# A change to a kernel

A Trainium2 kernel in raw Bass. Each change is traced through the code before it is run; then its result is given, and at the end why.

## The inputs

From the reference program:

~~~python
kernel_name = 'mk_gnn_ffn_d1_gnn_r8_6ff0ff'
~~~

The reference program's inputs, by name, type and shape:

~~~text
x: float32 [6250, 512]
src: int32 [100000]
dst: int32 [100000]
edge_attr_8: float32 [100000, 8]
L0_gnn_W: float32 [512, 512]
L0_gnn_b: float32 [512]
L0_gnn_w_att_src: float32 [8, 64]
L0_gnn_w_att_dst: float32 [8, 64]
L0_ffn_Wa: float32 [3, 160, 160]
L0_ffn_ba: float32 [3, 160]
L0_ffn_Ws: float32 [3, 160, 160]
L0_ffn_bs: float32 [3, 160]
~~~

## The kernel

This version passes the check below. Parts that the changes do not touch are left out, as marked.

~~~python
import math
from contextlib import ExitStack
import concourse.bass as bass
import numpy as np
from concourse import mybir
F32 = mybir.dt.float32
I32 = mybir.dt.int32
BF16 = mybir.dt.bfloat16
ALU = mybir.AluOpType
ACT = mybir.ActivationFunctionType
AX = mybir.AxisListType.X
P = 128
N, D, HEADS, E = 6250, 512, 8, 100000
# ... lines 14 to 17 left out
NODES = NODE_TILES * P
ROWS = NODES + P
NOWHERE = NODES
DC = D // P
HALF = D // 2 + HEADS // 2
ROW = 2 * HALF
GROUP = 7
GROUP_EDGES = P * GROUP
GROUPS = -(-E // GROUP_EDGES)
EDGE_TILES = GROUPS * GROUP
SLOTS = 6
EARLY_GROUPS = 2
# ... lines 30 to 42 stand in the diff
SAFE_WIDTH = 64.0
GE = 160
REM = GE - P
# ... lines 46 to 48 left out
OPS_AT = 16
PAIRS = OPS_AT + 18
COMBOS = [(0, 0), (0, 1), (1, 0), (1, 1)]
OUTS = 6
CHUNK = 4
CHUNKS = NODE_TILES // CHUNK
# ... lines 55 to 86 left out
def wait_alone(eng, semaphore, value, went_on):
    eng.wait_ge(semaphore, value)
    eng.sem_inc(went_on, 1)
# ... lines 90 to 93 left out
def split3(vector, wait, d, whole, hi, mid, lo, rest):
    vector.tensor_copy(hi, whole).then_inc(d["hi"], 1)
    wait(d["hi"], 1)
    vector.tensor_tensor(rest, whole, hi, ALU.subtract).then_inc(d["rest"], 1)
# ... lines 98 to 102 left out
    vector.tensor_copy(lo, rest).then_inc(d["lo"], 1)
def gather_group(pool, t, keep, g, freed=None):
    for j in range(GROUP):
        if freed is not None:
            freed(j)
        pool.indirect_dma_start(
            out=keep["gathered"][:, g % SLOTS, j, :], out_offset=None, in_=t["h"][:, :],
            in_offset=bass.IndirectOffsetOnAxis(ap=keep["src"][:, g, j:j + 1], axis=0)
        ).then_inc(keep["s_g"][g % SLOTS], 16)
def project(nc, top, banks, t, keep):
    with ExitStack() as ctx:
        def sb(name, shape, dt=F32):
            return ctx.enter_context(nc.sbuf_tensor(name, shape, dt))
        def sem(name):
            return top.enter_context(nc.semaphore(name))
# ... lines 118 to 130 left out
        zeros = sb("zeros", [P, ROW])
# ... lines 132 to 146 left out
        spread = sb("spread", [P, SPREAD])
        early = sb("early", [P, 2 * HEADS])
        late = sb("late", [P, 2 * HEADS])
# ... lines 150 to 155 left out
        rel = keep["rel"][:, :].rearrange("p (g j) -> p g j", j=GROUP)
        bases = keep["bases"]
        s_wt = sem("wt_loaded")
        s_bias, s_both, s_ident = sem("bias_loaded"), sem("w_both_loaded"), sem("ident_loaded")
        s_edges, s_dist, s_nodes = sem("edge_arrays_loaded"), sem("dist_loaded"), sem("node_no_loaded")
        s_w1, s_mlp = sem("w1_loaded"), sem("mlp_weights_loaded")
        s_part, s_zero, s_eps = sem("part_set"), sem("zeros_set"), sem("eps_set")
        s_ztab = sem("zeros_stored")
        s_x = [sem(f"x_loaded{i}") for i in range(X)]
        s_xT = [sem(f"xT_loaded{i}") for i in range(X)]
        s_out = [sem(f"hrow_stored{i}") for i in range(R)]
        s_ptab = [sem(f"parts_stored{i}") for i in range(2)]
        names = "mean wc centre squares std rstd h pre leak row prod esrc edst kept split chain turn reach w1".split()
        d = {k: sem("pro_" + k) for k in names}
# ... lines 170 to 172 left out
        with nc.Block() as block:
            @block.sync
            def _(sp):
# ... lines 176 to 196 left out
                sp.dma_start(w_both[:, :, :], t["w_both"]).then_inc(s_both, 16)
                load(2)
                sp.dma_start(keep["ident"][:, :], t["ident"]).then_inc(s_ident, 16)
# ... lines 200 to 205 stand in the diff
                    if u >= 3:
                        store(u - 3)
                    if u >= 5 and (u - 5) % BATCH == BATCH - 1:
                        store_parts((u - 5) // BATCH)
                    if u == 2:
                        for name in ("src", "dst"):
# ... lines 212 to 220 stand in the diff
                    if u == 6 + DIST_PIECES:
                        sp.dma_start(w1_raw[:, :, :], t["w1"]).then_inc(s_w1, 16)
                        sp.dma_start(w1_pick[:, :], t["w1_pick"]).then_inc(s_w1, 16)
# ... lines 224 to 226 left out
                        for name in ("b2", "b3", "countdown", "fold"):
                            sp.dma_start(keep[name][:, :], t[name]).then_inc(s_mlp, 16)
                        sp.dma_start(keep["digits"][:, :, :], t["digits"]).then_inc(s_mlp, 16)
# ... lines 230 to 237 stand in the diff
            def _(pool):
                nc.gpsimd.memset(part[:, :], 1.0 / D).then_inc(s_part, 1)
                nc.gpsimd.memset(eps[:, :], EPS).then_inc(s_eps, 1)
                nc.gpsimd.memset(zeros[:, :], 0.0).then_inc(s_zero, 1)
# ... lines 242 to 245 left out
                for n in range(NODE_TILES):
# ... lines 247 to 249 left out
                    pool.wait_ge(d["row"], n + 1)
                    for w in range(2):
# ... lines 252 to 258 stand in the diff
                    gather_group(pool, t, keep, g)
            @block.vector
            def _(dve):
# ... lines 262 to 264 left out
                def scale(n):
# ... lines 266 to 270 left out
                    nc.vector.scalar_tensor_tensor(
                        row_halves(hrow[:, n % R, :]), ps_h[n % B].rearrange("p (a d) -> p a d", a=2), rstd[:, n % X, :],
                        bias[:, :].rearrange("p (a d) -> p a d", a=2), ALU.mult, ALU.add).then_inc(d["pre"], 1)
# ... lines 274 to 278 left out
                def heads(n):
# ... lines 280 to 283 left out
                    nc.vector.tensor_reduce(keep["edst"][:, n * HEADS:(n + 1) * HEADS],
                                            prod[:, n % 2, 1, :].rearrange("p (h d) -> p h d", h=HEADS), AX,
                                            ALU.add).then_inc(d["edst"], 1)
                def split(b):
                    whole = keep["edst"][:, b * BATCH * HEADS:(b + 1) * BATCH * HEADS].rearrange("p (n h) -> p n h", h=HEADS)
                    hi, mid, lo = (parts3[:, b % 2, :, i, :] for i in range(3))
# ... lines 290 to 293 left out
                    nc.vector.tensor_copy(hi, whole).then_inc(d["split"], 1)
                    dve.wait_ge(d["split"], 5 * b + 1)
                    nc.vector.tensor_tensor(left, whole, hi, ALU.subtract).then_inc(d["split"], 1)
# ... lines 297 to 301 left out
                    nc.vector.tensor_copy(lo, left).then_inc(d["split"], 1)
                chained = 0
                def chain(ins):
                    nonlocal chained
                    chained += 1
                    ins.then_inc(d["chain"], 1)
                def after_chain():
                    dve.wait_ge(d["chain"], chained)
                def edges(step):
                    at = 2 * HEADS
# ... lines 312 to 314 left out
                        chain(nc.vector.tensor_copy(rel, keep["dst"][:, :, :]))
# ... lines 316 to 322 left out
                    elif step == 2:
                        after_chain()
                        chain(nc.vector.tensor_reduce(over[:, :], rel, AX, ALU.max))
                    elif step == 3:
                        chain(nc.vector.tensor_reduce(least[:, :], rel, AX, ALU.min))
                    elif step == 4:
                        after_chain()
                        chain(nc.vector.tensor_reduce(spread[:, at:at + 1], over[:, :], AX, ALU.max))
                        chain(nc.vector.tensor_reduce(spread[:, at + 1:at + 2], least[:, :], AX, ALU.min))
                        chain(nc.vector.tensor_reduce(spread[:, at + 2:at + 3], steps[:, :], AX, ALU.max))
                        chain(nc.vector.tensor_copy(spread[:, at + 3:at + 4], bases[:, 0:1]))
                        after_chain()
                        chain(nc.vector.tensor_tensor(over[:, 0:GROUPS - 1], over[:, 0:GROUPS - 1], steps[:, :],
                                                      ALU.subtract))
# ... lines 337 to 349 stand in the diff
                for c in range(DC):
                    dve.wait_ge(d["mean"], 1)
# ... lines 352 to 466 left out
def attend_any(nc, top, banks, t, keep, branch_semaphores):
    with ExitStack() as ctx:
        def sb(name, shape, dt=F32):
            return ctx.enter_context(nc.sbuf_tensor(name, shape, dt))
        def sem(name):
            branch_semaphores.append(top.enter_context(nc.semaphore(name)))
            return branch_semaphores[-1]
        before = sb("before", [P, P])
# ... lines 475 to 496 left out
        msg = sb("msg", [P, D])
        put_f = sb("put_f", [P, 1])
        zeros = sb("any_zeros", [P, ROW])
        maxima = sb("maxima", [P, NODE_TILES + 1, 2 * HEADS])
        src = keep["src"][:, :, :].rearrange("p g j -> p (g j)")
        dst = keep["dst"][:, :, :].rearrange("p g j -> p (g j)")
# ... lines 503 to 505 left out
        sums, weights = banks[3], banks[4]
        s_load, s_tables, s_blank, s_maxima = sem("edges_loaded"), sem("tables_set"), sem("zeros_blank"), sem("maxima_set")
        s_src, s_dst, s_dc, s_put = sem("src_idx_set"), sem("dst_idx_set"), sem("dcol_set"), sem("put_idx_set")
        s_pool_on = sem("pool_went_on")
# ... lines 510 to 512 left out
        done = {k: sem("any_" + k) for k in names}
        chain = "same earlier n_earlier put_f score e tile_max coef".split()
        s_chain = sem("any_chain")
        s_scaled = sem("any_scaled")
        with nc.Block() as block:
# ... lines 518 to 526 left out
            def _(pool):
                def gather(out, table, idx, semaphore):
                    pool.indirect_dma_start(out=out[:, :], out_offset=None, in_=table[:, :],
                                            in_offset=bass.IndirectOffsetOnAxis(ap=idx[:, :], axis=0)
                                            ).then_inc(semaphore, 16)
                def scatter(table, row, semaphore):
                    pool.indirect_dma_start(out=table[:, :],
                                            out_offset=bass.IndirectOffsetOnAxis(ap=put_idx[:, :], axis=0),
                                            in_=row[:, :], in_offset=None, bounds_check=ROWS - 1,
                                            oob_is_err=False).then_inc(semaphore, 16)
# ... lines 537 to 552 left out
            def _(dve):
# ... lines 554 to 561 left out
                for n in edge_turns(dve):
# ... lines 563 to 595 left out
                    for b in range(2):
                        last = nc.vector.tensor_tensor(
# ... lines 598 to 600 left out
                        if b == 0:
                            last.then_inc(done["masked"], 1)
                    last.then_inc(done["masked"], 1)
# ... lines 604 to 618 left out
                    nc.vector.tensor_tensor(wide(msg[:, :]), row_values(grow[:, :]), over_values(coef[:, :]), ALU.mult
                                            ).then_inc(done["msg"], 1)
                    dve.wait_ge(s_a, 16 * (n + 1))
                    nc.vector.tensor_tensor(row_values(arow[:, :]), row_values(arow[:, :]),
                                            over_values(exps[:, 0:HEADS]), ALU.mult).then_inc(s_scaled, 1)
                    nc.vector.tensor_tensor(row_heads(arow[:, :]), row_heads(arow[:, :]), by_half(exps[:, 0:HEADS]),
                                            ALU.mult).then_inc(s_scaled, 1)
                    dve.wait_ge(s_scaled, 2 * (n + 1))
                    dve.wait_ge(done["sums"], n + 1)
                    nc.vector.tensor_tensor(row_values(anew[:, :]), row_values(arow[:, :]), wide(sums[:, :]), ALU.add
                                            ).then_inc(done["anew"], 1)
                    nc.vector.tensor_tensor(row_heads(anew[:, :]), row_heads(arow[:, :]),
                                            by_half(weights[:, 0:HEADS]), ALU.add).then_inc(done["anew"], 1)
# ... lines 632 to 637 left out
            def _(pe):
                for n in edge_turns(pe):
# ... lines 640 to 643 left out
                    for h in range(HEADS):
                        k = h % (HEADS // 2)
                        last = nc.tensor.transpose(e_t[h // (HEADS // 2)][:, k * P:(k + 1) * P], e_wide[:, h, :],
                                                   keep["ident"][:, :])
                    last.then_inc(done["eT"], 1)
                    pe.wait_ge(done["msg"], n + 1)
                    nc.tensor.matmul(sums[:, :], same[:, :], msg[:, :], start=True, stop=True)
                    nc.tensor.matmul(weights[:, 0:HEADS], same[:, :], exps[:, HEADS:2 * HEADS], start=True,
                                     stop=True).then_inc(done["sums"], 1)
def attend_windows(nc, top, psum, t, keep, branch_semaphores):
    with ExitStack() as ctx:
        def sb(name, shape, dt=F32):
            return ctx.enter_context(nc.sbuf_tensor(name, shape, dt))
# ... lines 657 to 669 stand in the diff
        shift = sb("w_shift", [P, T, GROUP, HEADS])
# ... lines 671 to 682 stand in the diff
        wsum, stats, mean_var, std = keep["wsum"], keep["stats"], keep["mean_var"], keep["std"]
# ... lines 684 to 697 stand in the diff
            return member[:, g % M, j, :].bitcast(BF16).rearrange("p (c w) -> p c w", w=2)[:, :, 1]
        def rounds(lead, drain):
            for u in range(-lead, GROUPS + drain):
                yield u
        def stage(g, do):
            if 0 <= g < GROUPS:
                do(g)
        with nc.Block() as block:
            @block.sync
            def _(sp):
                def base_of(g):
                    return sp.value_load(keep["bases_int"][0:1, g:g + 1], min_val=0, max_val=NODES)
                def load_window(g):
                    base = base_of(g)
                    if g >= M:
                        sp.wait_ge(d["edge_dst"], g - M + 1)
                    sp.dma_start(window[:, g % M, :], t["shifts"][bass.ds(base, P), :]).then_inc(s_win[g % M], 16)
# ... lines 715 to 723 stand in the diff
                    for c in range(AHEAD):
                        rows = slice(c * CHUNK * P, (c + 1) * CHUNK * P)
# ... lines 726 to 753 stand in the diff
                    nc.vector.tensor_reduce(
                        at_dst[:, g % T, :, :], edge_dst(g).rearrange("p (j q c) -> p j c q", j=GROUP, q=3), AX, ALU.add
                    ).then_inc(d["at_dst"], 1)
                    dve.wait_ge(d["at_dst"], g + 1)
                    nc.vector.tensor_tensor(raised[:, :, :], at_dst[:, g % T, :, :], keep["reach"][:, 0:HEADS]
                                            .unsqueeze(1).to_broadcast([P, GROUP, HEADS]), ALU.add
                                            ).then_inc(d["raised"], 1)
                    dve.wait_ge(d["raised"], g + 1)
                    nc.vector.scalar_tensor_tensor(shift[:, g % T, :, :], raised[:, :, :], SLOPE, raised[:, :, :],
                                                   ALU.mult, ALU.max).then_inc(d["shift"], 1)
                def scores(g):
# ... lines 765 to 774 left out
                    if g >= T:
                        dve.wait_ge(d["ex"], g - T + 1)
                    nc.vector.tensor_tensor(diff[:, g % T, :, :], leaky[:, :, :], shift[:, g % T, :, :],
                                            ALU.subtract).then_inc(d["diff"], 1)
                def messages(g):
# ... lines 780 to 786 left out
                    for j in range(GROUP):
                        values = row_values(gathered[:, s, j, :])
                        nc.vector.tensor_tensor(
                            values, values, by_half(coef[:, j * HEADS:(j + 1) * HEADS]).unsqueeze(3)
                            .to_broadcast([P, 2, HEADS // 2, HD]), ALU.mult).then_inc(d["msg"], 1)
                def add_row(c, j):
# ... lines 793 to 802 left out
                    nc.vector.tensor_tensor(values, values, by_half(rsum[:, j, :]).unsqueeze(3)
                                            .to_broadcast([P, 2, HEADS // 2, HD]), ALU.mult).then_inc(fin["scaled"], 1)
                    dve.wait_ge(fin["scaled"], n + 1)
                    row = x[:, c, j, :].rearrange("p (a w) -> p a w", a=2)
                    nc.vector.tensor_tensor(row, row, row_halves(agg[:, j, :]), ALU.add).then_inc(fin["x1"], 1)
                    dve.wait_ge(fin["x1"], n + 1)
                    nc.vector.bn_stats(stats[:, j, :], x[:, c, j, :]).then_inc(fin["stats"], 1)
                def measure(c):
                    dve.wait_ge(fin["stats"], (c + 1) * CHUNK)
                    for j in range(CHUNK):
                        nc.vector.bn_aggr(mean_var[:, c, j, :], stats[:, j, :]).then_inc(fin["mean_var"], 1)
                def affine(c):
# ... lines 815 to 817 left out
                    nc.vector.scalar_tensor_tensor(offset[:, c, :], mean_var[:, c, :, 0], -1.0, rstd[:, c, :],
                                                   ALU.mult, ALU.mult).then_inc(fin["affine"], 1)
                    nc.vector.tensor_scalar_add(more[:, c, :], rstd[:, c, :], 1.0).then_inc(fin["affine"], 1)
                def front(u):
                    for c in range(AHEAD):
                        step = u - FRONT_ROUND - FRONT_STEP * c
# ... lines 824 to 826 left out
                            measure(c)
                        if step == 7:
# ... lines 829 to 844 stand in the diff
                    pe.wait_ge(d["member"], g + 1)
# ... lines 846 to 852 stand in the diff
                    pe.wait_ge(s_win[g % M], 16 * (g // M + 1))
                    if g >= 2:
# ... lines 855 to 861 stand in the diff
                        last = nc.tensor.matmul(sums_of(g)[:, a, :], member[:, g % M, j, :],
                                                gathered[:, g % S, j, a * HALF:(a + 1) * HALF], start=start, stop=stop)
                    return last
                def add_up(g):
# ... lines 866 to 889 stand in the diff
                    return nc.scalar.activation(out, in_, ACT.Copy)
                def exps(g):
                    act.wait_ge(d["diff"], g + 1)
                    nc.scalar.activation(rows_heads(gathered[:, g % S, :, :]), tiles_by_half(diff[:, g % T, :, :]),
                                         ACT.Exp).then_inc(d["ex"], 1)
                def turn_member(g):
# ... lines 896 to 907 stand in the diff
                        step = u - FRONT_ROUND - FRONT_STEP * c
                        if step == 5:
                            act.wait_ge(fin["mean_var"], (c + 1) * CHUNK)
                            nc.scalar.activation(std[:, c, :], mean_var[:, c, :, 1], ACT.Sqrt, bias=keep["eps"][:, 0:1]
                                                 ).then_inc(fin["std"], 1)
                        if step == 8:
                            act.wait_ge(fin["affine"], 2 * (c + 1))
                            for j in range(CHUNK):
# ... lines 916 to 918 left out
                copy(ident16[:, :], keep["ident"][:, :]).then_inc(s_i16, 1)
                for u in rounds(5, 2):
# ... lines 921 to 927 left out
def make_features(nc, dve, keep, spare, c, k):
    y, feats, flags, countdown, d = (keep[n] for n in ("y", "feats", "flags", "countdown", "d"))
    hits, best, first, ops_rest = (spare[n] for n in ("hits", "best", "first", "ops_rest"))
# ... lines 931 to 936 left out
    def spread(in_):
        return in_.unsqueeze(2).to_broadcast([P, k, 3, 2])
    codes = y[:, s, 0:k, X_OP_ADD:X_OP_SUB + 1]
    nc.vector.tensor_copy(ops(0), spread(codes)).then_inc(d["ops"], 1)
    for j in range(k):
        nc.vector.scalar_tensor_tensor(hits[:, j, :], y[:, s, j, 16:80], 0.5, countdown[:, :],
                                       ALU.is_gt, ALU.mult).then_inc(d["hits"], 1)
# ... lines 944 to 951 left out
    nc.vector.tensor_copy(ops(1), spread(ops_rest[:, 0:k, :])).then_inc(d["ops"], 1)
# ... lines 953 to 962 left out
    nc.vector.tensor_copy(ops(2), spread(ops_rest[:, 0:k, :])).then_inc(d["ops"], 1)
# ... lines 964 to 972 left out
def finish(nc, banks, t, keep, done):
    with ExitStack() as ctx:
        def sb(name, shape, dt=F32):
            return ctx.enter_context(nc.sbuf_tensor(f"{name}_after_{done}", shape, dt))
        C, X, A, R, F = CHUNK, X_SLOTS, AGG_SLOTS, OUT_SLOTS, 3
# ... lines 978 to 989 left out
        agg = [keep["agg_ahead"], from_ring(C, ROW)]
# ... lines 991 to 1000 left out
        ident16 = sb("fident16", [P, P], BF16)
# ... lines 1002 to 1023 left out
        s_i16, s_x, s_agg, s_out, d = (keep[n] for n in ("s_i16", "s_x", "s_agg", "s_out", "d"))
# ... lines 1025 to 1032 left out
        def rounds(lead, drain):
            return range(-lead, ALL + drain)
        def stage(c, do):
            if 0 <= c < ALL:
                do(c, size(c))
# ... lines 1038 to 1040 left out
        with nc.Block() as block:
            @block.sync
            def _(sp):
# ... lines 1044 to 1046 left out
                    rows = slice(c * C * P, (c * C + k) * P)
                    sp.dma_start(x(c)[:, 0:k, :], t["x"][rows, :].rearrange("(k p) n -> p k n", p=P)
                                 ).then_inc(s_x[c % X], 16)
# ... lines 1050 to 1055 stand in the diff
                def store(c, k):
                    sp.wait_ge(d["placed"], tiles(c + 1))
                    sp.wait_ge(d["tail"], TAIL_STEPS * (c + 1))
# ... lines 1059 to 1064 left out
                for c in rounds(4, 2):
                    front(c + 4, load_agg)
                    front(c + 4, load_x)
                    stage(c - 1, store)
# ... lines 1069 to 1071 left out
            def _(pool):
                def add_x(c, k):
                    pool.wait_ge(s_x[c % X], 16 * (c // X + 1))
                    for j in range(k):
                        pool.wait_ge(d["scaled"], tiles(c) + j + 1)
                        row = x(c)[:, j, :].rearrange("p (a w) -> p a w", a=2)
                        nc.gpsimd.tensor_tensor(row, row, row_halves(agg[c % A][:, j, :]), ALU.add).then_inc(d["x1"], 1)
                def choose(c, k):
# ... lines 1080 to 1083 left out
                    mark, add, sub = (flags[:, c % 2, 0:k, i] for i in range(3))
                    done = CHOOSE_STEPS * c
                    nc.gpsimd.tensor_tensor(picks[:, c % F, 0:k, 0], mark, add, ALU.mult).then_inc(d["choose"], 1)
                    nc.gpsimd.tensor_tensor(both[:, 0:k, 0], mark, sub, ALU.mult).then_inc(d["choose"], 1)
                    pool.wait_ge(d["choose"], done + 2)
                    nc.gpsimd.tensor_tensor(both[:, 0:k, 1], both[:, 0:k, 0], add, ALU.mult).then_inc(d["choose"], 1)
# ... lines 1090 to 1093 left out
                    nc.gpsimd.tensor_tensor(active[:, c % F, 0:k], picks[:, c % F, 0:k, 0], picks[:, c % F, 0:k, 1],
                                            ALU.add).then_inc(d["choose"], 1)
                    pool.wait_ge(d["choose"], done + 5)
                    nc.gpsimd.tensor_tensor(active2[:, c % F, 0:k], active[:, c % F, 0:k], active[:, c % F, 0:k],
                                            ALU.add).then_inc(d["choose"], 1)
# ... lines 1099 to 1160 left out
            def _(pe):
                def transpose(c, k):
                    pe.wait_ge(d["ops"], 5 * (c + 1))
                    pe.wait_ge(d["nibbles"], tiles(c + 1))
                    if c >= 1:
                        pe.wait_ge(d["featsT"], c)
                    for j in range(k):
                        last = nc.tensor.transpose(feats_t[0:PAIRS, j * P:(j + 1) * P], feats[:, c % 2, j, :],
                                                   ident16[:, :])
                    last.then_inc(d["feats_t"], 1)
# ... lines 1171 to 1184 left out
                def layer2_tiles(c, k):
                    w = k * P
                    for g in range(4):
                        part = slice(REM * g, REM * (g + 1))
                        last = nc.tensor.matmul(layer[g][:, 0:w], w2[part, 4 + g, :], h1[part, 4, 0:w], start=False,
                                                stop=True)
                    last.then_inc(d["mm2"], 1)
                    for g in range(4):
                        part = slice(REM * g, REM * (g + 1))
                        last = nc.tensor.matmul(layer[4][part, 0:w], w2[:, 8 + g, part], h1[:, g, 0:w], start=False,
# ... lines 1195 to 1206 left out
                def layer3_fold(c, k):
                    pe.wait_ge(d["outsT"], c + 1)
                    for j in range(k):
                        last = nc.tensor.matmul(y3[:, 8 * j:8 * j + 8], outsT[:, j * P:(j + 1) * P], fold[:, :],
# ... lines 1211 to 1319 left out
def program(nc, t):
    with ExitStack() as top:
        def sb(name, shape, dt=F32):
            return top.enter_context(nc.sbuf_tensor("k_" + name, shape, dt))
        keep = {
            "src": sb("src", [P, GROUPS, GROUP], I32),
            "dst": sb("dst", [P, GROUPS, GROUP], I32),
            "dist": sb("dist", [P, EDGE_TILES, HEADS]),
            "rel": sb("rel", [P, EDGE_TILES]),
            "bases": sb("bases", [P, GROUPS]),
# ... lines 1330 to 1339 left out
            "x_ahead": sb("x_ahead", [P, AHEAD, CHUNK, D]),
            "agg_ahead": sb("agg_ahead", [P, CHUNK, ROW]),
            "y": sb("y", [P, 2, CHUNK, HEAD]),
            "wsum": sb("wsum", [P, CHUNK, HEADS]),
            "stats": sb("fstats", [P, CHUNK, 6]),
            "mean_var": sb("fmean_var", [P, 2, CHUNK, 2]),
            "std": sb("fstd", [P, 2, CHUNK]),
            "rstd": sb("frstd", [P, 2, CHUNK]),
            "more": sb("more", [P, 2, CHUNK]),
            "offset": sb("offset", [P, 2, CHUNK]),
            "feats": sb("feats", [P, 2, CHUNK, PAIRS], BF16),
# ... lines 1351 to 1357 stand in the diff
        }
        psum = top.enter_context(nc.psum_tensor("bank", [P, 8, 512], F32))
        banks = [psum[:, i, :] for i in range(8)]
        t["h"] = nc.dram_tensor("table_h", (ROWS, ROW), F32).ap()
        t["agg"] = nc.dram_tensor("table_agg", (ROWS, ROW), F32).ap()
        t["maxima"] = nc.dram_tensor("table_maxima", (ROWS, 2 * HEADS), F32).ap()
        t["shifts"] = nc.dram_tensor("table_shifts", (ROWS, 3 * HEADS), BF16).ap()
# ... lines 1365 to 1371 stand in the diff
        names = ("wsum rsum scaled x1 stats mean_var std rstd affine y res ops nibbles best hits flags choose "
                 "feats_t featsT mm1 h1 mm2 h2 wide outsT y3 tail hot placed").split()
        keep["d"] = {k: sem("fin_" + k) for k in names}
        branch_semaphores = []
        keep["gathered"] = top.enter_context(nc.sbuf_tensor("gathered", [P, SLOTS, GROUP, ROW], F32))
# ... lines 1377 to 1381 left out
        with nc.Else():
            attend_windows(nc, top, psum, t, keep, branch_semaphores)
            finish(nc, banks, t, keep, AHEAD)
def layout(x, src, dst, edge_attr_8, L0_gnn_W, L0_gnn_b, L0_gnn_w_att_src, L0_gnn_w_att_dst,
# ... lines 1386 to 1414 left out
    for g, (net, pos) in enumerate(COMBOS):
        w, b = nets[net]
        last = slice(REM * g, REM * (g + 1))
        for part in range(3):
            rows = [(4 * part + pos, w[0][:, NIB_A]), (4 * part + 2 + pos, w[0][:, NIB_B]), (12 + part, b[0])]
            for i in range(3):
                at = OPS_AT + 6 * i + 2 * part
# ... lines 1422 to 1455 left out
~~~

## The check

Each version is built for the chip and then run in the instruction-level simulator with its race detector on. The run must end, and the outputs must be finite and agree with the reference within bounds. A version can fail by a data race, a semaphore race, a deadlock, NaN or inf, wrong values, a read of memory that it has not written, or a refusal by the build. The simulator fills memory that was never written with NaN and refuses most reads of bytes that still belong to an earlier tile. The race detector takes semaphore waits and drains, with what follows from them, as order. Queue order serves between TensorE's matmuls and transposes, except in the row-tile case below; on another engine it does not order a compute instruction's write after an earlier compute instruction's read, whatever the distance. It also counts as data races, when nothing orders them, two engines on one PSUM bank and 32-partition quadrant, reads included; two matmuls from different row tiles of one tiling mode into one bank and quadrant; and two Pool instructions in which different Q7 cores both read or both write the same 16 partitions, the cores being counted from each operand's start partition. A wait on an engine's compute instruction covers its earlier compute instructions. Most reads of SBUF or PSUM bytes last written under another tensor's name are refused, padding included.

## Change 1, to the kernel above

~~~diff
--- before.py
+++ after.py
@@ -30,13 +30,19 @@
 EARLY_TILES = 40
 BATCH = 7
 DIST_PIECES = 8
-MEASURES = 6
+MEASURES = 7
 AHEAD = 2
-READY = 60
-FRONT_ROUND = 68
+READY = 63
+FRONT_ROUND = 77
+REACH = 120
+COLS = REACH + 1
+SHARED = ((0, 64), (64, 96), (96, GROUPS))
+SHARED_ROUND = (68, 100)
+SHARED_BACK = (75, 107)
+LATE_CHUNK = 8
 FRONT_STEP = 12
 SPREAD = 2 * HEADS + MEASURES
-SPREAD_DONE = 20
+SPREAD_DONE = 21
 TINY = 1e-30
 FAR = 1 << 20
 LOWEST = -3e38
@@ -200,6 +206,7 @@
                 sp.wait_ge(s_zero, 1)
                 sp.dma_start(t["h"][NODES:ROWS, :], zeros[:, :]).then_inc(s_ztab, 16)
                 sp.dma_start(t["shifts"][NODES:ROWS, :], zeros[:, 0:3 * HEADS // 2].bitcast(BF16)).then_inc(s_ztab, 16)
+                sp.dma_start(t["agg"][0:1, :], zeros[0:1, :]).then_inc(s_ztab, 16)
                 for u in range(NODE_TILES + 3):
                     if u + 3 < NODE_TILES:
                         load(u + 3)
@@ -212,9 +219,13 @@
                             sp.dma_start(keep[name][:, :, :], t[name]).then_inc(s_edges, 16)
                         sp.dma_start(bases[:, :].bitcast(I32), t["first_dst"]).then_inc(s_edges, 16)
                         sp.dma_start(keep["node_no"][:, :], t["node_no"]).then_inc(s_nodes, 16)
-                        with nc.allow_non_contiguous_dma(reason="one column of node numbers"):
-                            sp.dma_start(keep["node_col"][:, :], t["node_no"][0:1, :].rearrange("o p -> p o")
+                        with nc.allow_non_contiguous_dma(reason="a column of first nodes"):
+                            sp.dma_start(keep["base_col"][:, :], t["dst"][0:1, :, 0:1].rearrange("o g j -> g (o j)")
                                          ).then_inc(s_nodes, 16)
+                            for i, (lo, hi) in enumerate(SHARED):
+                                sp.dma_start(keep["base_of"][0:hi - lo, i:i + 1],
+                                             t["dst"][0:1, lo:hi, 0:1].rearrange("o g j -> g (o j)")
+                                             ).then_inc(s_nodes, 16)
                     if 6 <= u < 6 + DIST_PIECES:
                         some = slice((u - 6) * EDGE_TILES // DIST_PIECES, (u - 5) * EDGE_TILES // DIST_PIECES)
                         sp.dma_start(keep["dist"][:, some, :], t["dist"][:, some, :]).then_inc(s_dist, 16)
@@ -230,8 +241,8 @@
                 store_parts(NODE_TILES // BATCH - 1)
                 sp.wait_ge(s_dist, 16 * DIST_PIECES)
                 sp.wait_ge(s_mlp, 16 * 7)
-                sp.wait_ge(s_nodes, 32)
-                sp.wait_ge(s_ztab, 32)
+                sp.wait_ge(s_nodes, 16 * (2 + len(SHARED)))
+                sp.wait_ge(s_ztab, 48)
                 for b in range(NODE_TILES // BATCH - 2, NODE_TILES // BATCH):
                     sp.wait_ge(s_ptab[b % 2], filled(b, 2))
             @block.gpsimd
@@ -252,7 +263,7 @@
                         nc.gpsimd.tensor_tensor(wide(prod[:, n % 2, w, :]), row_values(hrow[:, n % R, :]),
                                                 wide(w_both[:, w, :]), ALU.mult).then_inc(d["prod"], 1)
                 pool.wait_ge(s_edges, 48)
-                pool.wait_ge(s_ztab, 32)
+                pool.wait_ge(s_ztab, 48)
                 for n in range(NODE_TILES - R, NODE_TILES):
                     pool.wait_ge(s_out[n % R], filled(n, R))
                 for g in range(EARLY_GROUPS):
@@ -337,13 +348,16 @@
                     elif step == 5:
                         after_chain()
                         chain(nc.vector.tensor_reduce(spread[:, at + 4:at + 5], over[:, 0:GROUPS - 1], AX, ALU.max))
-                        chain(nc.vector.tensor_scalar(spread[:, at:at + 1], spread[:, at:at + 1], -float(P - 1), None,
+                        chain(nc.vector.tensor_scalar(spread[:, at:at + 1], spread[:, at:at + 1], -float(REACH), None,
                                                       ALU.add))
                         chain(nc.vector.tensor_scalar(spread[:, at + 5:at + 6], bases[:, READY + 1:READY + 2], -1.0,
                                                       float(AHEAD * CHUNK * P), ALU.mult, ALU.add))
+                        late = SHARED[2][0]
+                        chain(nc.vector.tensor_scalar(spread[:, at + 6:at + 7], bases[:, late:late + 1], -1.0,
+                                                      float(LATE_CHUNK * CHUNK * P), ALU.mult, ALU.add))
                         chain(nc.vector.tensor_scalar(spread[:, at + 1:at + 2], spread[:, at + 1:at + 2], -1.0, None,
                                                       ALU.mult))
-                        chain(nc.vector.tensor_scalar(spread[:, at + 2:at + 3], spread[:, at + 2:at + 3], -float(P),
+                        chain(nc.vector.tensor_scalar(spread[:, at + 2:at + 3], spread[:, at + 2:at + 3], -float(REACH),
                                                       None, ALU.add))
                 def highest_of(first, last):
                     return esrc[:, first:last, :, :].rearrange("p n s h -> p (s h) n")
@@ -657,13 +671,13 @@
         def sem(name):
             return branch_semaphores.pop() if branch_semaphores else top.enter_context(nc.semaphore(name))
         S = SLOTS
-        M = 8
+        M = 7
         T = 4
         Q = 3
         PARTS = 3 * HEADS
         gathered, s_g = keep["gathered"], keep["s_g"]
-        member = sb("member", [P, M, GROUP, P])
-        memberT = sb("memberT", [P, T, GROUP, P], BF16)
+        member = sb("member", [P, M, GROUP, COLS])
+        memberT = sb("memberT", [COLS, T, GROUP, P], BF16)
         window = sb("window", [P, M, PARTS], BF16)
         at_dst = sb("at_dst", [P, T, GROUP, HEADS])
         raised = sb("w_raised", [P, GROUP, HEADS])
@@ -671,12 +685,16 @@
         score = sb("w_score", [P, GROUP, HEADS])
         leaky = sb("w_leaky", [P, GROUP, HEADS])
         diff = sb("w_diff", [P, T, GROUP, HEADS])
-        summed = sb("summed", [P, Q, ROW])
-        carried = sb("carried", [P, GROUPS - 1])
+        summed = sb("summed", [COLS, Q, ROW])
+        most = SHARED[0][1]
+        shared = sb("shared", [GROUPS, ROW])
+        shared_before = sb("shared_before", [GROUPS, ROW])
+        base_col = sb("base_col_f", [GROUPS, 1])
+        same_base = sb("same_base", [GROUPS, most])
         ident16 = sb("w_ident16", [P, P], BF16)
         member_t = psum[:, 4, :].bitcast(BF16)
         coef = psum[:, 6, 0:GROUP * HEADS]
-        node_no = psum[:, 6, GROUP * HEADS:GROUP * HEADS + P]
+        node_no = psum[:, 6, GROUP * HEADS:GROUP * HEADS + COLS]
         rsum = sb("rsum_ahead", [P, CHUNK, HEADS])
         spare = feature_spare(sb)
         x, agg, y = keep["x_ahead"], keep["agg_ahead"], keep["y"]
@@ -684,14 +702,22 @@
         rstd, more, offset = keep["rstd"], keep["more"], keep["offset"]
         fin = keep["d"]
         s_no_kept = sem("node_no_kept")
-        s_carried, s_i16 = sem("carried_set"), sem("w_ident16_set")
+        s_same, s_i16 = sem("same_base_set"), sem("w_ident16_set")
+        s_merged, s_whole = sem("shared_merged"), sem("shared_whole")
+        s_back = keep["s_back"]
         s_pool_on = sem("w_pool_went_on")
         s_put = [sem(f"w_stored{i}") for i in range(Q)]
         s_win = [sem(f"w_window_loaded{i}") for i in range(M)]
         names = ("member member_t memberT edge_dst at_dst raised shift score leaky diff ex coef msg sums evac").split()
         d = {k: sem("w_" + k) for k in names}
         def sums_of(g):
-            return psum[:, 2 * (g % 2):2 * (g % 2) + 2, 0:HALF]
+            return psum[0:COLS, 2 * (g % 2):2 * (g % 2) + 2, 0:HALF]
+        def merged(i):
+            at = SHARED_ROUND[i] if i < 2 else GROUPS
+            lo, hi = SHARED[i]
+            return psum[lo:hi, 2 * (at % 2):2 * (at % 2) + 2, 0:HALF]
+        def stored(g):
+            return 48 * (g // Q + 1)
         def edge_dst(g):
             return psum[:, 5 if g % 2 else 7, 0:GROUP * PARTS]
         def member16(g, j):
@@ -715,9 +741,13 @@
                 def store(g):
                     base = base_of(g)
                     if g >= 1:
-                        sp.wait_ge(s_put[(g - 1) % Q], 16 * ((g - 1) // Q + 1))
+                        sp.wait_ge(s_put[(g - 1) % Q], stored(g - 1))
+                    sp.dma_start(shared_before[g:g + 1, :], t["agg"][bass.ds(base, 1), :]
+                                 ).then_inc(s_put[g % Q], 16)
                     sp.wait_ge(d["evac"], g + 1)
-                    sp.dma_start(t["agg"][bass.ds(base, P), :], summed[:, g % Q, :]).then_inc(s_put[g % Q], 16)
+                    sp.dma_start(t["agg"][1:, :][bass.ds(base, REACH), :], summed[1:COLS, g % Q, :]
+                                 ).then_inc(s_put[g % Q], 16)
+                    sp.dma_start(shared[g:g + 1, :], summed[0:1, g % Q, :]).then_inc(s_put[g % Q], 16)
                 for u in rounds(6, 2):
                     stage(u + 6, load_window)
                     stage(u - 2, store)
@@ -726,28 +756,39 @@
                         if u == 20 + c:
                             sp.dma_start(x[:, c, :, :], t["x"][rows, :].rearrange("(k p) n -> p k n", p=P)
                                          ).then_inc(keep["s_x"][c], 16)
-                        if u == READY + 3 + FRONT_STEP * c:
+                        if u == FRONT_ROUND - 4 + FRONT_STEP * c:
                             if c == 0:
-                                sp.wait_ge(s_put[READY % Q], 16 * (READY // Q + 1))
+                                sp.wait_ge(s_back, 16)
                             else:
                                 sp.wait_ge(fin["x1"], CHUNK * c)
                             sp.dma_start(agg[:, :, :], t["agg"][rows, :].rearrange("(k p) n -> p k n", p=P)
                                          ).then_inc(keep["s_agg"][c], 16)
                 for g in range(GROUPS - Q, GROUPS):
-                    sp.wait_ge(s_put[g % Q], 16 * (g // Q + 1))
+                    sp.wait_ge(s_put[g % Q], stored(g))
             @block.gpsimd
             def _(pool):
+                def put_shared(i):
+                    lo, hi = SHARED[i]
+                    wait_alone(pool, s_whole, i + 1, s_pool_on)
+                    pool.indirect_dma_start(
+                        out=t["agg"][:, :], out_offset=bass.IndirectOffsetOnAxis(ap=keep["base_of"][0:hi - lo, i:i + 1], axis=0),
+                        in_=shared[lo:hi, :], in_offset=None, bounds_check=ROWS - 1, oob_is_err=False
+                    ).then_inc(s_back, 16)
                 for g in range(EARLY_GROUPS, GROUPS):
                     gather_group(pool, t, keep, g, None if g < S else (
                         lambda j: wait_alone(pool, d["sums"], (g - S) * GROUP + j + 1, s_pool_on)))
+                    for i in range(2):
+                        if g == SHARED_BACK[i]:
+                            put_shared(i)
+                put_shared(2)
             @block.vector
             def _(dve):
                 def make_member(g):
                     if g >= M:
                         dve.wait_ge(d["sums"], GROUP * (g - M + 1))
                     nc.vector.tensor_tensor(
-                        member[:, g % M, :, :], node_no.unsqueeze(1).to_broadcast([P, GROUP, P]),
-                        keep["rel"][:, g * GROUP:(g + 1) * GROUP].unsqueeze(2).to_broadcast([P, GROUP, P]),
+                        member[:, g % M, :, :], node_no.unsqueeze(1).to_broadcast([P, GROUP, COLS]),
+                        keep["rel"][:, g * GROUP:(g + 1) * GROUP].unsqueeze(2).to_broadcast([P, GROUP, COLS]),
                         ALU.is_equal).then_inc(d["member"], 1)
                 def look_up(g):
                     dve.wait_ge(d["edge_dst"], g + 1)
@@ -829,16 +870,33 @@
                             affine(c)
                         if step == 10:
                             make_features(nc, dve, keep, spare, c, CHUNK)
-                nc.vector.tensor_copy(node_no, keep["node_no"][:, :]).then_inc(s_no_kept, 1)
-                nc.vector.scalar_tensor_tensor(carried[:, :], keep["bases"][:, 0:GROUPS - 1], keep["node_col"][:, 0:1],
-                                               keep["bases"][:, 1:], ALU.add, ALU.is_equal).then_inc(s_carried, 1)
+                def whole_shared(i):
+                    lo, hi = SHARED[i]
+                    dve.wait_ge(s_merged, i + 1)
+                    dve.wait_ge(s_put[(hi - 1) % Q], stored(hi - 1))
+                    nc.vector.tensor_tensor(shared[lo:hi, :].rearrange("p (a w) -> p a w", a=2), merged(i),
+                                            shared_before[lo:hi, :].rearrange("p (a w) -> p a w", a=2), ALU.add
+                                            ).then_inc(s_whole, 1)
+                def same_bases():
+                    nc.vector.tensor_copy(base_col[:, :], keep["base_col"][:, :]).then_inc(s_same, 1)
+                    dve.wait_ge(s_same, 1)
+                    for lo, hi in SHARED:
+                        nc.vector.tensor_scalar(same_base[lo:hi, 0:hi - lo], keep["bases"][lo:hi, lo:hi],
+                                                base_col[lo:hi, 0:1], None, ALU.is_equal).then_inc(s_same, 1)
+                nc.vector.tensor_copy(node_no, keep["node_no"][:, 0:COLS]).then_inc(s_no_kept, 1)
                 dve.wait_ge(s_no_kept, 1)
                 for u in rounds(5, 0):
                     stage(u, scores)
                     stage(u + 1, look_up)
                     stage(u + 5, make_member)
                     stage(u, messages)
+                    if u == READY:
+                        same_bases()
+                    for i in range(2):
+                        if u == SHARED_ROUND[i]:
+                            whole_shared(i)
                     front(u)
+                whole_shared(2)
             @block.tensor
             def _(pe):
                 def transpose(g):
@@ -846,7 +904,7 @@
                     if g >= 1:
                         pe.wait_ge(d["memberT"], g)
                     for j in range(GROUP):
-                        last = nc.tensor.transpose(member_t[:, j * P:(j + 1) * P], member16(g, j), ident16[:, :])
+                        last = nc.tensor.transpose(member_t[0:COLS, j * P:(j + 1) * P], member16(g, j), ident16[:, :])
                     last.then_inc(d["member_t"], 1)
                 def at_edges(g):
                     pe.wait_ge(d["memberT"], g + 1)
@@ -855,7 +913,7 @@
                         pe.wait_ge(d["at_dst"], g - 1)
                     for j in range(GROUP):
                         last = nc.tensor.matmul(edge_dst(g)[:, j * PARTS:(j + 1) * PARTS], memberT[:, g % T, j, :],
-                                                window[:, g % M, :], start=True, stop=True)
+                                                window[0:COLS, g % M, :], start=True, stop=True)
                     last.then_inc(d["edge_dst"], 1)
                 def add_tile(g, j, start, stop):
                     for a in range(2):
@@ -866,24 +924,28 @@
                     pe.wait_ge(d["member"], g + 1)
                     if g >= 2:
                         pe.wait_ge(d["evac"], g - 1)
-                    for j in range(GROUP - 1):
+                    for i in range(2):
+                        if g == SHARED_ROUND[i]:
+                            merge(i)
+                            pe.wait_ge(s_whole, i + 1)
+                    for j in range(GROUP):
                         pe.wait_ge(d["msg"], g * GROUP + j + 1)
-                        add_tile(g, j, j == 0, False).then_inc(d["sums"], 1)
-                def add_carried(g):
-                    if g >= 1:
-                        pe.wait_ge(d["evac"], g)
-                        for a in range(2):
-                            nc.tensor.matmul(sums_of(g)[0:1, a, :], carried[:, g - 1:g],
-                                             summed[:, (g - 1) % Q, a * HALF:(a + 1) * HALF], start=False, stop=False)
-                    pe.wait_ge(d["msg"], (g + 1) * GROUP)
-                    add_tile(g, GROUP - 1, False, True).then_inc(d["sums"], 1)
+                        add_tile(g, j, j == 0, j == GROUP - 1).then_inc(d["sums"], 1)
+                def merge(i):
+                    lo, hi = SHARED[i]
+                    pe.wait_ge(s_same, 1 + len(SHARED))
+                    pe.wait_ge(s_put[(hi - 1) % Q], stored(hi - 1))
+                    for a in range(2):
+                        last = nc.tensor.matmul(merged(i)[:, a, :], same_base[lo:hi, 0:hi - lo],
+                                                shared[lo:hi, a * HALF:(a + 1) * HALF], start=True, stop=True)
+                    last.then_inc(s_merged, 1)
                 pe.wait_ge(s_i16, 1)
-                pe.wait_ge(s_carried, 1)
-                for u in rounds(5, 1):
+                for u in rounds(5, 0):
                     stage(u + 3, at_edges)
                     stage(u + 5, transpose)
-                    stage(u - 1, add_carried)
                     stage(u, add_up)
+                pe.wait_ge(d["evac"], GROUPS)
+                merge(2)
             @block.scalar
             def _(act):
                 def copy(out, in_):
@@ -896,12 +958,12 @@
                     act.wait_ge(d["member_t"], g + 1)
                     if g >= T:
                         act.wait_ge(d["edge_dst"], g - T + 1)
-                    copy(memberT[:, g % T, :, :], member_t[:, 0:GROUP * P].rearrange("p (j c) -> p j c", j=GROUP)
+                    copy(memberT[:, g % T, :, :], member_t[0:COLS, 0:GROUP * P].rearrange("p (j c) -> p j c", j=GROUP)
                          ).then_inc(d["memberT"], 1)
                 def evacuate(g):
                     act.wait_ge(d["sums"], GROUP * (g + 1))
                     if g >= Q:
-                        act.wait_ge(s_put[g % Q], 16 * (g // Q))
+                        act.wait_ge(s_put[g % Q], stored(g - Q))
                     copy(summed[:, g % Q, :].rearrange("p (a w) -> p a w", a=2), sums_of(g)).then_inc(d["evac"], 1)
                 def front(u):
                     for c in range(AHEAD):
@@ -1050,6 +1112,8 @@
                 def load_agg(c, k):
                     if c >= A:
                         sp.wait_ge(d["x1"], tiles(c - A + 1))
+                    if done and c >= LATE_CHUNK:
+                        sp.wait_ge(keep["s_back"], 16 * len(SHARED))
                     rows = slice(c * C * P, (c * C + k) * P)
                     sp.dma_start(agg[c % A][:, 0:k, :], t["agg"][rows, :].rearrange("(k p) n -> p k n", p=P)
                                  ).then_inc(s_agg[c % A], 16)
@@ -1351,7 +1415,8 @@
             "flags": sb("flags", [P, 2, CHUNK, 3]),
             "reach": sb("reach", [P, 2 * HEADS]),
             "node_no": sb("node_no", [P, P]),
-            "node_col": sb("node_col", [P, 1]),
+            "base_col": sb("base_col", [GROUPS, 1], I32),
+            "base_of": sb("base_of", [SHARED[0][1], len(SHARED)], I32),
             "general": sb("general", [P, 1], I32),
             "ident": top.enter_context(nc.sbuf_tensor("ident", [P, P], F32)),
             "edst": top.enter_context(nc.sbuf_tensor("edst", [P, NODE_TILES * HEADS], F32)),
@@ -1365,7 +1430,7 @@
         keep["s_g"] = [top.enter_context(nc.semaphore(f"gathered{i}")) for i in range(SLOTS)]
         def sem(name):
             return top.enter_context(nc.semaphore(name))
-        keep["s_i16"] = sem("fin_ident16_set")
+        keep["s_i16"], keep["s_back"] = sem("fin_ident16_set"), sem("shared_put_back")
         keep["s_x"] = [sem(f"chunk_x_loaded{i}") for i in range(X_SLOTS)]
         keep["s_agg"] = [sem(f"chunk_agg_loaded{i}") for i in range(AGG_SLOTS)]
         keep["s_out"] = [sem(f"out_stored{i}") for i in range(OUT_SLOTS)]
~~~

### Trace

1. Hunks in order.
 - Constants: MEASURES 7, READY 63, FRONT_ROUND 77, REACH 120, COLS 121, SHARED ranges, rounds 68/100, put-backs 75/107, LATE_CHUNK 8, SPREAD_DONE 21.
 - `project`, SP: a third zero store, `t["agg"][0:1, :]` on `s_ztab`; `node_col` becomes `base_col` and three `base_of` columns on `s_nodes`; waits 80 and 48.
 - `project`, Pool: wait 48. Vector: limits at REACH, new column `at + 6`.
 - `attend_windows` buffers: M 8 to 7; `member`, `memberT`, `summed` cut to 121; `shared`, `shared_before`, `same_base` added, `carried` gone; semaphores `s_same`, `s_merged`, `s_whole`, `s_back`.
 - SP `store`: three DMAs on `s_put`. Agg load at round 73 + 12c.
 - Pool: `put_shared`, an indirect write to `agg`.
 - Vector: `same_bases`, `whole_shared`. PE: `add_carried` gone, `merge` added. ACT: waits use `stored`.
 - `finish`: `load_agg` waits `s_back` 48 from chunk 8.
 - `program`: `base_col`, `base_of`, `s_back`.

2. Counts. GROUPS is ceil(100000/896) = 112. `s_nodes` gets node_no, base_col and three base_of loads: 5 x 16 = 80, equal to `16 * (2 + len(SHARED))`. `s_ztab` gets 3 x 16 = 48. SPREAD is 16 + 7 = 23, and `at + 6` is column 22. One more `chain` makes SPREAD_DONE 21. The new column reads only `bases`. These close.

3. Space: `member` falls from 8·7·128·4 = 28672 to 7·7·121·4 = 23716 bytes per partition. `shared` and `shared_before` add 2080 each, `same_base` 256. `carried` gives back 444. The net is a reduction in the branch; `base_col` and `base_of` are a few bytes.

4. `s_put`: can a wait be met by the wrong increment? Store g adds 48 to slot g % 3. Store 0 waits for nothing; store 1 waits `stored(0)` = 48 on slot 0; store 3 issues after `stored(2)`, and store 1 was issued after `stored(0)`. Slot 0 is therefore at 48 before store 3 adds its first 16 for `shared_before`. ACT's evacuate(3) waits 48. At g = 63 the value is 48·22 = 1056; at 111 it is 48·38 = 1824. No mixed increments.

5. Values. Group g writes `summed[1:121]` to rows base+1..base+120 and its row 0 to `shared[g]`. `shared_before[g]` reads agg[base_g] after `stored(g - 1)`, so where base_g differs from the previous group's base it holds the previous group's partial sum for that node. Group 0 reads row 0, zeroed in `project`. If several groups share a base, `same_base` sums their rows and each writes the same value. A base equal across 63/64 needs a node with more than 896 edges, where the mean degree is 16. Steps up to 120 leave no unwritten rows, and the largest row index is 1 + 6272 + 119 = 6392 < 6400. Values close.

6. `merge` operands. i = 0: K rows 0..63, output partitions 0..63; i = 1: rows and outputs 64..95; i = 2: rows and outputs 96..111. All starts are at 0/64/96, as the Trainium skill's tensor-engine page requires. Rounds 68, 100 and 112 are even, so banks 0 and 1. `pe.wait_ge(d["evac"], g - 1)` at 68 says group 66 has left those banks. PE then waits `s_whole` before `add_tile(68)`, so Vector's read is not met by a write. The last merge waits all evacuations. Row tile 64 against the full-height matmuls is ordered by the same waits. `same_bases` makes 1 + 3 = 4 increments, and PE waits 4.

7. Shapes: `transpose` takes [128, 121] to [121, 128] with an even count per slice. `at_edges` contracts 121 partitions of `memberT` and `window[0:COLS]`. `node_no` ends at column 56 + 121 = 177 of bank 6. `summed` is wholly written from `psum[0:COLS]` before its stores. Nothing unwritten is read.

8. Deadlock? Round 68: Vector has done `look_up(69)`, `make_member(73)` and `messages(68)`, then waits `s_merged`. PE passes at_edges(71) (at_dst 70, met) and transpose(73), then merges, needing store 63, issued in SP round 65. With M = 7, make_member(73) needs sums through group 66, complete at PE round 66. SP at round 73 stops on `s_back` 16. Pool needs gather 75, hence sums of group 69; windows to 79 are loaded, and evac up to 74 needs only store 71, which is issued. Put-back 0 then needs round 68. It proceeds. At round 85 SP waits x1 of chunk 0, made in Vector rounds from 77 on with windows to 91 loaded. The loop closes. ACT's round order is left out, but no visible line makes it wait on group 68 earlier.

9. First put-back against the agg load of chunks 0 and 1: `bases[64] >= 1024` is tested, and `s_back` 16 comes from put 0 alone, because put 1 (g = 107) needs windows that SP loads only after that wait. Ordered. Stores of later groups go above row 1024.

10. Second put-back. Who waits for `s_back` 32? The uses of `s_back` are `sp.wait_ge(s_back, 16)` and `if done and c >= LATE_CHUNK` with 48. The name is new, so left-out unchanged lines cannot wait on it. Put 1 writes rows bases[64..95]. With the sorted `dst` of the reference program these are about 2050 to 4530. Chunk 7 is rows 3584..4095, so about six of those rows lie in it. `finish` loads chunk 7 with `c >= 8` false. The test `bases[96] >= 4096` excuses chunks below 8 only from put 2, not from put 1. The end of the SP block waits only `s_put`.

11. Does something else order it? `x1` gives an order after Pool compute instructions, not after a DMA issued from Pool. Gathers 108..111 follow put 1 on Pool's queue and Vector waits for them. The skill's DMA page says a SWDGE copy posts its increment from all 16 engines, each landing after that engine's earlier writes; that is an argument for the chip. The same page gives the completion semaphore as the author's only ordering and warns that one queue does not order two DMAs. Whether the detector credits the later gather is not shown. The suspicion stays open, leaning to a race.

12. Third put-back: its source. `put_shared(2)` is Pool's last instruction in the block, with no `wait_ge` there for its completion. It reads `shared[96:112]`, which belongs to `attend_windows`' ExitStack. `finish` then allocates its own tensors in the freed space, and writes those used for chunks 2 to 7 before any wait on 48. `shared` lies roughly 40 KiB into the branch's space. The allocation lines of `finish` are left out, so an overlap is not certain.

13. Weighing: arithmetic, counts, banks and rounds close. Two accesses have no `wait_ge` on `s_back`: agg rows of put 1 read by chunks below 8, visible in the printed lines, and reuse of `shared` under put 2, dependent on layout. The first is ordered if later gathers on the same queue count as order. The forecast is a data race.

Verdict before the run: it fails with a data race (chance of passing: 36 in 100).

### Result

The version passed the check. It also gave the right result on a Trainium2 chip.

## Why change 1 passed

A near version failed with a semaphore race:

~~~text
SemaphoreRace: DVE (I-15274) waits for semaphore $217 any_exps >= 1024, which can be met by SP (I-5580) (incremented it to 16), SP (I-5617) (incremented it to 32), SP (I-5654) (incremented it to 48), SP (I-5691) (incremented it to 64), SP (I-5728) (incremented it to 80), SP (I-5765) (incremented it to 96), SP (I-5802) (incremented it to 112), SP (I-5839) (incremented it to 128), SP (I-5876) (incremented it to 144), SP (I-5913) (incremented it to 160), SP (I-5950) (incremented it to 176), SP (I-5987) (incremented it to 192), SP (I-6024) (incremented it to 208), SP (I-6061) (incremented it to 224), SP (I-6098) (incremented it to 240), SP (I-6135) (incremented it to 256), SP (I-6172) (increment [cut]
~~~

From that version to this one:

~~~diff
--- before.py
+++ after.py
@@ -704,5 +704,5 @@
         s_no_kept = sem("node_no_kept")
         s_same, s_i16 = sem("same_base_set"), sem("w_ident16_set")
-        s_merged, s_whole, s_before = sem("shared_merged"), sem("shared_whole"), sem("shared_before_read")
+        s_merged, s_whole = sem("shared_merged"), sem("shared_whole")
         s_back = keep["s_back"]
         s_pool_on = sem("w_pool_went_on")
@@ -718,5 +718,5 @@
             return psum[lo:hi, 2 * (at % 2):2 * (at % 2) + 2, 0:HALF]
         def stored(g):
-            return 32 * (g // Q + 1)
+            return 48 * (g // Q + 1)
         def edge_dst(g):
             return psum[:, 5 if g % 2 else 7, 0:GROUP * PARTS]
@@ -743,5 +743,6 @@
                     if g >= 1:
                         sp.wait_ge(s_put[(g - 1) % Q], stored(g - 1))
-                    sp.dma_start(shared_before[g:g + 1, :], t["agg"][bass.ds(base, 1), :]).then_inc(s_before, 16)
+                    sp.dma_start(shared_before[g:g + 1, :], t["agg"][bass.ds(base, 1), :]
+                                 ).then_inc(s_put[g % Q], 16)
                     sp.wait_ge(d["evac"], g + 1)
                     sp.dma_start(t["agg"][1:, :][bass.ds(base, REACH), :], summed[1:COLS, g % Q, :]
@@ -873,5 +874,5 @@
                     lo, hi = SHARED[i]
                     dve.wait_ge(s_merged, i + 1)
-                    dve.wait_ge(s_before, 16 * hi)
+                    dve.wait_ge(s_put[(hi - 1) % Q], stored(hi - 1))
                     nc.vector.tensor_tensor(shared[lo:hi, :].rearrange("p (a w) -> p a w", a=2), merged(i),
                                             shared_before[lo:hi, :].rearrange("p (a w) -> p a w", a=2), ALU.add
~~~

The riskiest place is the wait before Vector reads `shared_before`. In the near version those DMAs incremented one `s_before`, and `dve.wait_ge(s_before, 16 * hi)` asked for 16 · 64 = 1024 in `whole_shared(0)`. `store(g)` waited only for `s_put` of store g - 1, which did not include read g - 1, so no wait ordered the increments of the reads of several groups on one semaphore. To the detector, increments of later reads could fill the count in place of an earlier read's increment. The message shows that form: a wait for 1024 met by many SP increments. It prints `any_exps`, likely because `sem` reuses names by `branch_semaphores.pop()`.

The passing version puts the read on `s_put[g % Q]`, counts 48 per store and keeps `sp.wait_ge(s_put[(g - 1) % Q], stored(g - 1))`. Read g therefore starts only when all three DMAs of store g - 1 have landed. `stored(63)` = 48 · 22 = 1056 on slot 0 can be met only by stores 0, 3, ..., 63, and reaching it implies reads 0 to 63. The rule is in the message and in the Trainium skill's DMA page: two DMAs in flight must not share a semaphore when a wait is to count the increment of only one of them and nothing orders the other's.

The trace in hindsight. Step 4 was right and closed this risk. Step 11 went wrong: it left put 1 against the chunk 7 load open and leaned to a race, although it had seen that gathers 108..111 follow the scatter and are waited for. SP's final `sp.wait_ge(s_put[g % Q], stored(g))` for group 111 follows `d["evac"]`, then `d["sums"]`, then `d["msg"]`, whose products use gather 111, issued after put 1 on Pool. The DMA page says a SWDGE copy posts on all 16 engines, each increment landing after that engine's earlier writes across its queues, so that gather's full count covers put 1. The step quoted this and then gave more weight to the general warning about two DMAs on one queue. The given rule that a wait on an engine's compute instruction covers its earlier compute instructions does not speak of DMAs issued from Pool.

Step 12 raised reuse of `shared` under `put_shared(2)`. The detector reported no race there, so it should not have supported the forecast.

To carry over. When a DMA gets its own counter in a loop, check for each wait that every increment it does not count is ordered after that wait or after the increments it counts. Before calling a SWDGE write unawaited, look for a later SWDGE DMA on the same queue whose full count reaches the reader.
